# A change to a kernel

A Trainium2 kernel in Tile for eight cores. Each change is traced through the code before it is run; then its result is given, and at the end why.

## The inputs

From the reference program:

~~~python
kernel_name = 'mk_cond_resid_d4_seqx_r2_b9a6c9'
~~~

The reference program's inputs, by name, type and shape, before any split over the cores:

~~~text
x: bfloat16 [128, 128, 2048]
cond_128: bfloat16 [128, 128]
fside_S_0: bfloat16 [128]
L0_cond_weight: bfloat16 [128, 32, 9]
L0_cond_c_weight: bfloat16 [128, 128]
L1_cond_W0: bfloat16 [128, 128]
L1_cond_b0: bfloat16 [128]
L1_cond_W1: bfloat16 [128, 128]
L1_cond_b1: bfloat16 [128]
L1_cond_W2: bfloat16 [128, 8]
L1_cond_b2: bfloat16 [8]
L1_cond_weight: bfloat16 [8, 128, 128, 1]
L1_cond_bias_k: bfloat16 [8, 128]
L2_cond_W0: bfloat16 [128, 128]
L2_cond_b0: bfloat16 [128]
L2_cond_W1: bfloat16 [128, 128]
L2_cond_b1: bfloat16 [128]
L2_cond_W2: bfloat16 [128, 8]
L2_cond_b2: bfloat16 [8]
L2_cond_weight: bfloat16 [8, 128, 128, 1]
L2_cond_bias_k: bfloat16 [8, 128]
L3_cond_weight: bfloat16 [128, 32, 9]
L3_cond_c_weight: bfloat16 [128, 128]
~~~

## The kernel

This version passes the check below.

~~~python
from contextlib import ExitStack
from concourse import bass, mybir
from concourse.libnrt import ArmIdentity, get_dma_mask_from_physical
from concourse.masks import make_identity
NB = 18
NSLOT = 4
NRING = 9
NARMS = 128
L = 2048
H = L // 4
BF = mybir.dt.bfloat16
F32 = mybir.dt.float32
ACTF = mybir.ActivationFunctionType
ALU = mybir.AluOpType
AX = mybir.AxisListType
ET = mybir.EngineType
def input_shard_spec():
    return {}
def _routes():
    arms = [ArmIdentity(k, n=NARMS) for k in range(NARMS)]
    return {a.logical: a for a in arms}
def kernel(tc, ins, outs):
    nc = tc.nc
    out = outs[0]
    x = ins["x"]
    with ExitStack() as es:
        pool = es.enter_context(tc.tile_pool(name="keep", bufs=1))
        pbig = es.enter_context(tc.tile_pool(name="pbig", bufs=6, space=bass.MemoryType.PSUM))
        psml = es.enter_context(tc.tile_pool(name="psml", bufs=2, space=bass.MemoryType.PSUM))
        def ps_small(shape, dt, name):
            return psml.tile(shape, dt, name=name, tag="psml")
        def pbig_tile(name, shape=(128, H), dt=F32):
            return pbig.tile(list(shape), dt, name=name, tag="pbig")
        def sb(name, shape, dt=BF, tag=None):
            return pool.tile(shape, dt, name=name, tag=tag or name)
        def pair(name, shape, dt=BF):
            return [sb(f"{name}{i}", shape, dt) for i in range(2)]
        rbuf = sb("rbuf", [128, NSLOT, 7, L])
        o_ring = [sb(f"o{i}", [128, L]) for i in range(NRING)]
        xn = pair("xn", [128, L])
        X_t = pair("X", [128, 4, 514])
        P_t = pair("P", [128, 4, 514])
        y_t = pair("y", [128, 4, H])
        acc_t = pair("acc", [128, 128], F32)
        m0_t = pair("m0", [128, 129])
        m1_t = pair("m1", [128, 128])
        MT_t = pair("MT", [128, 128])
        bm_t = pair("bm", [128, 4], F32)
        ident = sb("ident", [128, 129])
        cond = sb("cond", [128, 128])
        W0 = pair("W0", [128, 128])
        W1 = pair("W1", [128, 128])
        W2 = sb("W2", [128, 2, 8])
        brow = sb("brow", [1, 5, 128])
        b2row = sb("b2row", [1, 2, 8])
        bk = sb("bk", [8, 2, 128])
        wn = pair("wn", [128, 32, 9])
        wp = pair("wp", [128, 16, 32])
        cw = pair("cw", [128, 128])
        wk = pair("wk", [128, 8, 128])
        w2T = sb("w2T", [128, 8, 128])
        Wt = pair("Wt", [128, 12, 128])
        onesb = sb("onesb", [1, 128])
        warm = sb("warm", [1, 8], F32)
        S = sb("S", [128, 4, 32])
        G = sb("G", [128, 4], F32)
        condT = sb("condT", [128, NB])
        bias = sb("bias", [128, 2, NB], F32)
        ex = sb("ex", [128, 2, NB, 8], F32)
        att = sb("att", [128, 2, NB, 8], F32)
        rs = sb("rs", [128, 2, NB], F32)
        bkT = sb("bkT", [128, 2, 8], F32)
        bv = sb("bv", [128, 2, NB], F32)
        b1v = sb("b1v", [128, NB])
        b2rep = sb("b2rep", [128, 4, NB], F32)
        dg = o_ring[NRING - 1][:].rearrange("p (i k c) -> p i k c", i=2, k=8)
        zeros = o_ring[0]
        ident_sq = ident[:, 0:128]
        def load_x(r, p):
            b = p * 2 + r if r < 2 else p * 16 + (r - 2)
            nc.sync.dma_start(out=xn[r % 2][:], in_=x[bass.ds(b, 1), :, :].rearrange("o c l -> (o c) l"))
        def load_wk(i):
            nc.sync.dma_start(
                out=wk[i][:],
                in_=ins[f"L{i + 1}_cond_weight"][:, :, :, :].rearrange("k o i u -> o k (i u)"),
            )
        phys = _routes()
        es.enter_context(tc.manual_schedule())
        nc.vector.memset(zeros[:, 0:128], 0.0)
        nc.scalar.dma_start(out=cond[:], in_=ins["cond_128"][:, :])
        nc.sync.dma_start(out=wn[0][:], in_=ins["L0_cond_weight"][:, :, :])
        pid_sp = nc.sync.partition_id()
        for i in (0, 1):
            nc.scalar.dma_start(out=W0[i][:], in_=ins[f"L{i + 1}_cond_W0"][:, :])
        for i in (0, 1):
            nc.scalar.dma_start(out=W1[i][:], in_=ins[f"L{i + 1}_cond_W1"][:, :])
        load_x(0, pid_sp)
        nc.sync.dma_start(out=cw[0][:], in_=ins["L0_cond_c_weight"][:, :])
        load_wk(0)
        load_wk(1)
        for i in (0, 1):
            nc.gpsimd.dma_start(out=brow[:, i, :], in_=ins[f"L{i + 1}_cond_b0"][:].unsqueeze(0))
        nc.gpsimd.memset(ident[:, 128:129], 0.0)
        make_identity(nc, ident_sq)
        for i in (0, 1):
            nc.gpsimd.dma_start(out=brow[:, 2 + i, :], in_=ins[f"L{i + 1}_cond_b1"][:].unsqueeze(0))
        for i in (0, 1):
            nc.gpsimd.dma_start(out=W2[:, i, :], in_=ins[f"L{i + 1}_cond_W2"][:, :])
        for i in (0, 1):
            nc.gpsimd.dma_start(out=b2row[:, i, :], in_=ins[f"L{i + 1}_cond_b2"][:].unsqueeze(0))
        nc.gpsimd.dma_start(out=brow[:, 4, :], in_=ins["fside_S_0"][:].unsqueeze(0))
        for i in (0, 1):
            nc.gpsimd.dma_start(out=bk[:, i, :], in_=ins[f"L{i + 1}_cond_bias_k"][:, :])
        nc.vector.memset(onesb[:], 1.0)
        for P in X_t + P_t:
            nc.vector.memset(P[:, :, 0:1], 0.0)
            nc.vector.memset(P[:, :, 513:514], 0.0)
        for w in wp:
            nc.vector.memset(w[:, 0:3, :], 0.0)
            nc.vector.memset(w[:, 12:16, :], 0.0)
        nc.vector.memset(G[:], 0.0)
        for g in range(4):
            nc.vector.memset(G[32 * g : 32 * g + 32, g : g + 1], 1.0)
        nc.scalar.activation(warm[:], onesb[:, 0:8], ACTF.Gelu)
        pid = nc.partition_id()
        load_x(1, pid_sp)
        nc.sync.dma_start(out=wn[1][:], in_=ins["L3_cond_weight"][:, :, :])
        nc.sync.dma_start(out=cw[1][:], in_=ins["L3_cond_c_weight"][:, :])
        def warm_pe(n):
            pz = ps_small([128, 128], F32, "pz")
            for _ in range(n):
                nc.tensor.matmul(pz[:], lhsT=zeros[:, 0:128], rhs=zeros[:, 0:128], start=True, stop=True)
        def evac(eng, o, i, b=None):
            if eng == "A":
                if b is None:
                    nc.scalar.copy(o, i)
                else:
                    nc.scalar.activation(o, i, ACTF.Identity, bias=b)
            elif b is None:
                nc.vector.tensor_copy(o, i)
            else:
                nc.vector.tensor_scalar(o, i, b, None, op0=ALU.add)
        def wp_fill(i, eng):
            eng.tensor_copy(wp[i][:, 3:12, :], wn[i][:].rearrange("p c t -> p t c"))
            eng.tensor_tensor(wp[i][:, 7, :], wp[i][:, 7, :], S[:, 0, :], op=ALU.add)
        def conv_weights(i, engs):
            for a in range(0, 12, 4):
                pw = pbig_tile("pw", (128, 4, 128), BF)
                for b in range(4):
                    nc.tensor.transpose(
                        pw[:, b, :],
                        wp[i][:, a + b : a + b + 4, :].rearrange("p t c -> p (t c)"),
                        ident_sq,
                    )
                evac(engs[a // 4], Wt[i][:, a : a + 4, :], pw[:])
        def conv_bias(i):
            pc = ps_small([128, 128], BF, "pc")
            nc.tensor.transpose(pc[:], cw[i][:], ident_sq)
            cwT = sb(f"cwT{i}", [128, 128])
            nc.vector.tensor_copy(cwT[:], pc[:])
            pb = ps_small([128, NB], F32, "pb")
            nc.tensor.matmul(pb[:], lhsT=cwT[:], rhs=condT[:], start=True, stop=False)
            nc.tensor.matmul(pb[:], lhsT=brow[:, 4, :], rhs=onesb[:, 0:NB], start=False, stop=True)
            nc.vector.tensor_copy(bias[:, i, :], pb[:])
        def mlp(W, rhs, rows, h):
            ph = ps_small([128, 2, NB], F32, "ph")
            for i in (0, 1):
                nc.tensor.matmul(ph[:, i, :], lhsT=W[i][:], rhs=rhs(i), start=True, stop=False)
                nc.tensor.matmul(
                    ph[:, i, :], lhsT=brow[:, rows + i, :], rhs=onesb[:, 0:NB], start=False, stop=True
                )
            nc.scalar.activation(h[:], ph[:], ACTF.Gelu)
        def logits(r0, n):
            lg = ps_small([128, 2, n, 8], F32, "lg")
            direct = n <= 2
            for i in (0, 1):
                for r in range(n):
                    if direct:
                        nc.tensor.matmul(
                            lg[:, i, r, :], lhsT=onesb[:], rhs=b2row[:, i, :], start=True, stop=False
                        )
                    nc.tensor.matmul(
                        lg[:, i, r, :],
                        lhsT=h2[:, i, r0 + r : r0 + r + 1].broadcast_to([128, 128]),
                        rhs=W2[:, i, :],
                        start=not direct,
                        stop=True,
                    )
            return lg
        def softmax(lg, r0, n):
            mx = sb(f"mx{r0}", [128, 2, n], F32)
            d = sb(f"d{r0}", [128, 2, n, 8], F32)
            e = ex[:, :, r0 : r0 + n, :]
            src = lg
            if n > 2:
                pb2 = ps_small([128, 2, 8], F32, "pb2")
                nc.tensor.matmul(pb2[:], lhsT=onesb[:], rhs=b2row[:], start=True, stop=True)
                b2all = sb("b2all", [128, 2, 8], F32)
                nc.vector.tensor_copy(b2all[:], pb2[:])
                nc.vector.tensor_tensor(
                    d[:], lg[:], b2all[:].unsqueeze(2).broadcast_to([128, 2, n, 8]), op=ALU.add
                )
                src = d
            nc.vector.tensor_reduce(mx[:], src[:], axis=AX.X, op=ALU.max)
            nc.vector.tensor_tensor(
                d[:], src[:], mx[:].unsqueeze(3).broadcast_to([128, 2, n, 8]), op=ALU.subtract
            )
            nc.scalar.activation(e, d[:], ACTF.Exp)
        def normalise(r0, n):
            rr = slice(r0, r0 + n)
            mx = sb(f"sm{r0}", [128, 2, n], F32)
            nc.vector.tensor_reduce(mx[:], ex[:, :, rr, :], axis=AX.X, op=ALU.add)
            nc.vector.reciprocal(rs[:, :, rr], mx[:])
        def attention(r0, n):
            rr = slice(r0, r0 + n)
            nc.vector.tensor_tensor(
                att[:, :, rr, :],
                ex[:, :, rr, :],
                rs[:, :, rr].unsqueeze(3).broadcast_to([128, 2, n, 8]),
                op=ALU.mult,
            )
        def mix_bias(r0, n):
            rr = slice(r0, r0 + n)
            pr = sb(f"pr{r0}", [128, 2, n, 8], F32, tag=f"d{r0}")
            nc.vector.tensor_tensor(
                pr[:], att[:, :, rr, :], bkT[:].unsqueeze(2).broadcast_to([128, 2, n, 8]), op=ALU.mult
            )
            nc.vector.tensor_reduce(bv[:, :, rr], pr[:], axis=AX.X, op=ALU.add)
            nc.vector.tensor_copy(b1v[:, rr], bv[:, 0, rr])
            gb = sb(f"gb{r0}", [128, 4, n])
            nc.vector.tensor_tensor(
                gb[:],
                G[:].unsqueeze(2).broadcast_to([128, 4, n]),
                bv[:, 1, rr].unsqueeze(1).broadcast_to([128, 4, n]),
                op=ALU.mult,
            )
            p4 = ps_small([128, 4, n], F32, "p4")
            nc.tensor.matmul(p4[:], lhsT=S[:].rearrange("p a b -> p (a b)"), rhs=gb[:], start=True, stop=True)
            nc.vector.tensor_copy(b2rep[:, :, rr], p4[:])
        def mats_mm(r):
            m0, m1, MT, bm = m0_t[r % 2], m1_t[r % 2], MT_t[r % 2], bm_t[r % 2]
            pm = ps_small([128, 132], F32, "pm")
            nc.tensor.matmul(pm[:, 0:128], lhsT=m0[:, 0:128], rhs=m1[:], start=True, stop=True)
            for g in range(4):
                for j in range(4):
                    nc.tensor.matmul(
                        pm[32 * j : 32 * j + 32, 128 + g : 129 + g],
                        lhsT=m1[:, 32 * g : 32 * g + 32],
                        rhs=b1v[:, r : r + 1],
                        start=True,
                        stop=True,
                    )
            nc.scalar.copy(MT[:], pm[:, 0:128])
            nc.vector.tensor_tensor(bm[:], pm[:, 128:132], b2rep[:, :, r], op=ALU.add)
        def stt_ops(r):
            ops = []
            for k in range(8):
                for i, w in ((0, wk[0]), (1, w2T)):
                    m = (m0_t, m1_t)[i][r % 2][:, 0:128]
                    acc = acc_t[i]
                    def op(i=i, k=k, w=w, m=m, acc=acc):
                        nc.vector.scalar_tensor_tensor(
                            m if k == 7 else acc[:],
                            w[:, k, :],
                            att[:, i, r, k : k + 1],
                            ident_sq if k == 0 else acc[:],
                            op0=ALU.mult,
                            op1=ALU.add,
                        )
                    ops.append(op)
            return ops
        queue = []
        def pop(n):
            for _ in range(min(n, len(queue))):
                queue.pop(0)()
        def poly_g(r, g, eng):
            ps = pbig_tile("psx")
            xv = xn[r % 2][:].rearrange("p (m j) -> p j m", j=4)
            for j in range(4):
                nc.tensor.matmul(
                    ps[32 * j : 32 * j + 32, :],
                    lhsT=ident[:, 32 * g : 32 * g + 32],
                    rhs=xv[:, j, :],
                    start=True,
                    stop=True,
                )
            evac(eng, X_t[r % 2][:, g, 1:513], ps[:])
        def conv_jp(i, r, jp, eng):
            src = (X_t, P_t)[i][r % 2]
            if i == 0:
                dst = y_t[r % 2][:, jp, :]
            else:
                dst = o_ring[r % NRING][:].rearrange("p (m j) -> p m j", j=4)[:, :, jp]
            ps = pbig_tile("psc")
            for s in range(3):
                for g in range(4):
                    nc.tensor.matmul(
                        ps[32 * g : 32 * g + 32, :],
                        lhsT=Wt[i][:, 4 * s - jp + 3, 32 * g : 32 * g + 32],
                        rhs=src[:, g, s : s + H],
                        start=s == 0,
                        stop=s == 2,
                    )
            evac(eng, dst, ps[:], bias[:, i, r : r + 1])
        def mix_g(r, g, eng):
            y, MT, bm = y_t[r % 2], MT_t[r % 2], bm_t[r % 2]
            ps = pbig_tile("psm")
            for j in range(4):
                nc.tensor.matmul(
                    ps[32 * j : 32 * j + 32, :],
                    lhsT=MT[:, 32 * g : 32 * g + 32],
                    rhs=y[:, j, :],
                    start=True,
                    stop=True,
                )
            evac(eng, P_t[r % 2][:, g, 1:513], ps[:], bm[:, g : g + 1])
        def body(r, hi, after_mix=None):
            for g in range(4):
                mix_g(r, g, "ADAA"[g])
                if g == 1:
                    pop(4)
            if after_mix:
                after_mix()
            if r + 1 < hi:
                for jp in range(4):
                    conv_jp(0, r + 1, jp, "ADAA"[jp])
                    if jp == 1:
                        pop(4)
            if r + 2 < hi:
                for g in range(4):
                    poly_g(r + 2, g, "ADAA"[g])
                    if g == 1:
                        pop(4)
                if r + 4 < hi:
                    load_x(r + 4, pid)
            for jp in range(4):
                conv_jp(1, r, jp, "ADAA"[jp])
                if jp == 1:
                    pop(16)
                    if r + 1 < hi:
                        mats_mm(r + 1)
            if r + 2 < hi:
                queue.extend(stt_ops(r + 2))
        warm_pe(14)
        pt = ps_small([128, 128], BF, "pt")
        nc.tensor.transpose(pt[:], cond[:], ident_sq)
        nc.vector.tensor_copy(condT[:, 0:2], pt[:, bass.ds(pid * 2, 2)])
        nc.vector.tensor_copy(condT[:, 2:NB], pt[:, bass.ds(pid * 16, 16)])
        for g in range(4):
            q = slice(32 * g, 32 * g + 32)
            nc.vector.tensor_copy(S[q, :, :], ident[q, q].unsqueeze(1).broadcast_to([32, 4, 32]))
        wp_fill(0, nc.vector)
        warm_pe(8)
        conv_weights(0, "ADA")
        h1 = sb("h1", [128, 2, NB])
        h2 = sb("h2", [128, 2, NB])
        warm_pe(4)
        mlp(W0, lambda i: condT[:], 0, h1)
        poly_g(0, 0, "A")
        poly_g(0, 1, "D")
        mlp(W1, lambda i: h1[:, i, :], 2, h2)
        nc.scalar.activation(warm[:], onesb[:, 0:8], ACTF.Exp)
        poly_g(0, 2, "D")
        poly_g(0, 3, "A")
        lg = logits(0, 2)
        softmax(lg, 0, 2)
        conv_bias(0)
        for k in range(8):
            nc.vector.tensor_scalar(dg[:, 0, k, :], ident_sq, ex[:, 0, 0, k : k + 1], None, op0=ALU.mult)
        for k in range(8):
            nc.gpsimd.tensor_scalar(dg[:, 1, k, :], ident_sq, ex[:, 1, 0, k : k + 1], None, op0=ALU.mult)
        wp_fill(1, nc.gpsimd)
        conv_jp(0, 0, 0, "A")
        conv_jp(0, 0, 1, "A")
        conv_jp(0, 0, 2, "A")
        normalise(0, 2)
        pa = ps_small([128, 256], F32, "pa")
        for k in range(8):
            nc.tensor.matmul(pa[:, 0:128], lhsT=dg[:, 0, k, :], rhs=wk[0][:, k, :], start=k == 0, stop=k == 7)
        conv_jp(0, 0, 3, "D")
        for k in range(8):
            nc.tensor.matmul(pa[:, 128:256], lhsT=wk[1][:, k, :], rhs=dg[:, 1, k, :], start=k == 0, stop=k == 7)
        for i, m in ((0, m0_t[0]), (1, m1_t[0])):
            nc.vector.scalar_tensor_tensor(
                m[:, 0:128],
                pa[:, 128 * i : 128 * i + 128],
                rs[:, i, 0:1],
                ident_sq,
                op0=ALU.mult,
                op1=ALU.add,
            )
        pk = ps_small([128, 2, 8], BF, "pk")
        for i in (0, 1):
            nc.tensor.transpose(pk[:, i, :], bk[:, i, :], ident[0:8, 0:8])
        nc.vector.tensor_copy(bkT[:], pk[:])
        attention(0, 2)
        mix_bias(0, 2)
        mats_mm(0)
        conv_weights(1, "DAD")
        conv_bias(1)
        for a in (0, 4):
            pw = pbig_tile("pw2", (128, 4, 128), BF)
            for b in range(4):
                nc.tensor.transpose(pw[:, b, :], wk[1][:, a + b, :], ident_sq)
            evac("AD"[a // 4], w2T[:, a : a + 4, :], pw[:])
        for g in range(4):
            poly_g(1, g, "ADAD"[g])
        queue.extend(stt_ops(1))
        def rest():
            lg = logits(2, NB - 2)
            softmax(lg, 2, NB - 2)
            normalise(2, NB - 2)
            attention(2, NB - 2)
            mix_bias(2, NB - 2)
        with tc.collective(replica_groups=[list(range(8))], shared_outs=[rbuf[:]], sems=2 * NSLOT + 1) as cc:
            recv, credit, done = cc.sems[:NSLOT], cc.sems[NSLOT : 2 * NSLOT], cc.sems[2 * NSLOT]
            def exchange(lo, hi):
                for arm in tc.SwitchCoreId(engines=[ET.Pool, ET.SP], n=NARMS):
                    rank = arm.logical % 8
                    base = arm.logical - rank
                    root = phys[base]
                    if rank != 0:
                        mask = get_dma_mask_from_physical(int(arm), int(root))
                        for r in range(lo, hi):
                            s = r % NSLOT
                            if r >= NSLOT:
                                cc.wait_inc(credit[s], 1, block_collective=True)
                            cc.remote_dma(
                                rbuf[:, s, rank - 1, :],
                                o_ring[r % NRING][:],
                                remote_sem=recv[s],
                                pid=root.pa.pnc,
                                routing_id=root.pa.rid,
                                dma_engine_mask=mask,
                            )
                        continue
                    peers = [phys[base + p] for p in range(1, 8)]
                    tot = sum(bin(get_dma_mask_from_physical(int(q), int(arm))).count("1") for q in peers)
                    if lo == 0:
                        for r in range(2):
                            nc.sync.dma_start(out=out[r, :, :], in_=o_ring[r][:])
                    sent = 0
                    for r in range(lo, hi):
                        s = r % NSLOT
                        cc.wait_inc(recv[s], tot, acquire=[rbuf[:, s, :, :]])
                        for p in range(1, 8):
                            b = 2 * p + r if r < 2 else 16 * p + r - 2
                            nc.sync.dma_start(out=out[b, :, :], in_=rbuf[:, s, p - 1, :])
                        if r + NSLOT < NB:
                            for p, q in enumerate(peers):
                                m = get_dma_mask_from_physical(int(arm), int(q))
                                cc.remote_sem_update(
                                    credit[s],
                                    pid=q.pa.pnc,
                                    routing_id=q.pa.rid,
                                    dma_engine_mask=m & -m,
                                    release=[rbuf[:, s, p, :]],
                                    local_sem=done,
                                )
                                sent += 1
                    if sent:
                        cc.wait_inc(done, sent, block_collective=True)
            cut = NRING
            with tc.If(pid > 0) as cmp:
                state = list(queue)
                load_x(2, pid)
                load_x(3, pid)
                for r in range(cut):
                    body(r, NB, rest if r == 0 else None)
                saved = list(queue)
            with cmp.Else():
                queue[:] = state
                for r in range(2):
                    body(r, 2)
            queue[:] = saved
            exchange(0, cut)
            with tc.If(pid > 0):
                for r in range(cut, NB):
                    body(r, NB)
            exchange(cut, NB)
~~~

## The check

Each version is built for the chip and then run in the instruction-level simulator with its race detector on. The run must end, and the outputs must be finite and agree with the reference within bounds. A version can fail by a data race, a semaphore race, a deadlock, NaN or inf, wrong values, a read of memory that it has not written, or a refusal by the build. The simulator fills memory that was never written with NaN and refuses most reads of bytes that still belong to an earlier tile. Tile gives a tile its slot at its first write; tiles of one tag take their slots in the order in which the code first writes them, while other ready work may be reordered; a deadlock over slots is found when the kernel is built.

## Change 1, to the kernel above

~~~diff
--- before.py
+++ after.py
@@ -156,7 +156,7 @@
         def conv_bias(i):
             pc = ps_small([128, 128], BF, "pc")
             nc.tensor.transpose(pc[:], cw[i][:], ident_sq)
-            cwT = sb(f"cwT{i}", [128, 128])
+            cwT = sb(f"cwT{i}", [128, 128], tag="cwT")
             nc.vector.tensor_copy(cwT[:], pc[:])
             pb = ps_small([128, NB], F32, "pb")
             nc.tensor.matmul(pb[:], lhsT=cwT[:], rhs=condT[:], start=True, stop=False)
@@ -172,7 +172,7 @@
             nc.scalar.activation(h[:], ph[:], ACTF.Gelu)
         def logits(r0, n):
             lg = ps_small([128, 2, n, 8], F32, "lg")
-            direct = n <= 2
+            direct = n == 1
             for i in (0, 1):
                 for r in range(n):
                     if direct:
@@ -187,25 +187,22 @@
                         stop=True,
                     )
             return lg
-        def softmax(lg, r0, n):
+        def shifted_logits(src, r0, n):
             mx = sb(f"mx{r0}", [128, 2, n], F32)
-            d = sb(f"d{r0}", [128, 2, n, 8], F32)
-            e = ex[:, :, r0 : r0 + n, :]
-            src = lg
-            if n > 2:
-                pb2 = ps_small([128, 2, 8], F32, "pb2")
-                nc.tensor.matmul(pb2[:], lhsT=onesb[:], rhs=b2row[:], start=True, stop=True)
-                b2all = sb("b2all", [128, 2, 8], F32)
-                nc.vector.tensor_copy(b2all[:], pb2[:])
-                nc.vector.tensor_tensor(
-                    d[:], lg[:], b2all[:].unsqueeze(2).broadcast_to([128, 2, n, 8]), op=ALU.add
-                )
-                src = d
+            d = sb(f"d{r0}", [128, 2, n, 8], F32) if n == 1 else src
             nc.vector.tensor_reduce(mx[:], src[:], axis=AX.X, op=ALU.max)
             nc.vector.tensor_tensor(
                 d[:], src[:], mx[:].unsqueeze(3).broadcast_to([128, 2, n, 8]), op=ALU.subtract
             )
-            nc.scalar.activation(e, d[:], ACTF.Exp)
+            return d
+        def exp_by_tanh(d, r0, n):
+            t = sb(f"t{r0}", [128, 2, n, 8], F32)
+            nc.scalar.activation(t[:], d[:], ACTF.Tanh, scale=0.5)
+            nc.vector.tensor_scalar(d[:], t[:], -1.0, 1.0, op0=ALU.mult, op1=ALU.add)
+            nc.vector.reciprocal(d[:], d[:])
+            nc.vector.scalar_tensor_tensor(
+                ex[:, :, r0 : r0 + n, :], t[:], 1.0, d[:], op0=ALU.add, op1=ALU.mult
+            )
         def normalise(r0, n):
             rr = slice(r0, r0 + n)
             mx = sb(f"sm{r0}", [128, 2, n], F32)
@@ -285,48 +282,46 @@
                     stop=True,
                 )
             evac(eng, X_t[r % 2][:, g, 1:513], ps[:])
-        def conv_jp(i, r, jp, eng):
+        def conv_jp(i, r, jp, eng, lo=0, hi=H):
             src = (X_t, P_t)[i][r % 2]
             if i == 0:
-                dst = y_t[r % 2][:, jp, :]
+                dst = y_t[r % 2][:, jp, lo:hi]
             else:
-                dst = o_ring[r % NRING][:].rearrange("p (m j) -> p m j", j=4)[:, :, jp]
+                dst = o_ring[r % NRING][:].rearrange("p (m j) -> p m j", j=4)[:, lo:hi, jp]
             ps = pbig_tile("psc")
             for s in range(3):
                 for g in range(4):
                     nc.tensor.matmul(
-                        ps[32 * g : 32 * g + 32, :],
+                        ps[32 * g : 32 * g + 32, 0 : hi - lo],
                         lhsT=Wt[i][:, 4 * s - jp + 3, 32 * g : 32 * g + 32],
-                        rhs=src[:, g, s : s + H],
+                        rhs=src[:, g, s + lo : s + hi],
                         start=s == 0,
                         stop=s == 2,
                     )
-            evac(eng, dst, ps[:], bias[:, i, r : r + 1])
-        def mix_g(r, g, eng):
+            evac(eng, dst, ps[:, 0 : hi - lo], bias[:, i, r : r + 1])
+        def mix_g(r, g, eng, lo=0, hi=H):
             y, MT, bm = y_t[r % 2], MT_t[r % 2], bm_t[r % 2]
             ps = pbig_tile("psm")
             for j in range(4):
                 nc.tensor.matmul(
-                    ps[32 * j : 32 * j + 32, :],
+                    ps[32 * j : 32 * j + 32, 0 : hi - lo],
                     lhsT=MT[:, 32 * g : 32 * g + 32],
-                    rhs=y[:, j, :],
+                    rhs=y[:, j, lo:hi],
                     start=True,
                     stop=True,
                 )
-            evac(eng, P_t[r % 2][:, g, 1:513], ps[:], bm[:, g : g + 1])
-        def body(r, hi, after_mix=None):
+            evac(eng, P_t[r % 2][:, g, 1 + lo : 1 + hi], ps[:, 0 : hi - lo], bm[:, g : g + 1])
+        def body(r, hi, poly_ahead=True, bias_late=False):
             for g in range(4):
                 mix_g(r, g, "ADAA"[g])
                 if g == 1:
                     pop(4)
-            if after_mix:
-                after_mix()
             if r + 1 < hi:
                 for jp in range(4):
                     conv_jp(0, r + 1, jp, "ADAA"[jp])
                     if jp == 1:
                         pop(4)
-            if r + 2 < hi:
+            if r + 2 < hi and poly_ahead:
                 for g in range(4):
                     poly_g(r + 2, g, "ADAA"[g])
                     if g == 1:
@@ -337,47 +332,54 @@
                 conv_jp(1, r, jp, "ADAA"[jp])
                 if jp == 1:
                     pop(16)
+                    if bias_late:
+                        mix_bias(2, NB - 2)
                     if r + 1 < hi:
                         mats_mm(r + 1)
             if r + 2 < hi:
                 queue.extend(stt_ops(r + 2))
-        warm_pe(14)
+        warm_pe(10)
+        for g in range(4):
+            q = slice(32 * g, 32 * g + 32)
+            nc.vector.tensor_copy(S[q, :, :], ident[q, q].unsqueeze(1).broadcast_to([32, 4, 32]))
         pt = ps_small([128, 128], BF, "pt")
         nc.tensor.transpose(pt[:], cond[:], ident_sq)
         nc.vector.tensor_copy(condT[:, 0:2], pt[:, bass.ds(pid * 2, 2)])
         nc.vector.tensor_copy(condT[:, 2:NB], pt[:, bass.ds(pid * 16, 16)])
-        for g in range(4):
-            q = slice(32 * g, 32 * g + 32)
-            nc.vector.tensor_copy(S[q, :, :], ident[q, q].unsqueeze(1).broadcast_to([32, 4, 32]))
         wp_fill(0, nc.vector)
-        warm_pe(8)
+        warm_pe(10)
         conv_weights(0, "ADA")
         h1 = sb("h1", [128, 2, NB])
         h2 = sb("h2", [128, 2, NB])
-        warm_pe(4)
         mlp(W0, lambda i: condT[:], 0, h1)
         poly_g(0, 0, "A")
+        conv_bias(0)
         poly_g(0, 1, "D")
         mlp(W1, lambda i: h1[:, i, :], 2, h2)
-        nc.scalar.activation(warm[:], onesb[:, 0:8], ACTF.Exp)
-        poly_g(0, 2, "D")
+        poly_g(0, 2, "A")
+        lg = logits(0, 1)
+        d0 = shifted_logits(lg, 0, 1)
+        exp_by_tanh(d0, 0, 1)
         poly_g(0, 3, "A")
-        lg = logits(0, 2)
-        softmax(lg, 0, 2)
-        conv_bias(0)
-        for k in range(8):
-            nc.vector.tensor_scalar(dg[:, 0, k, :], ident_sq, ex[:, 0, 0, k : k + 1], None, op0=ALU.mult)
-        for k in range(8):
-            nc.gpsimd.tensor_scalar(dg[:, 1, k, :], ident_sq, ex[:, 1, 0, k : k + 1], None, op0=ALU.mult)
         wp_fill(1, nc.gpsimd)
+        halves = [(i, k) for i in (0, 1) for k in range(8)]
+        for i, k in halves[:10]:
+            nc.vector.tensor_scalar(dg[:, i, k, :], ident_sq, ex[:, i, 0, k : k + 1], None, op0=ALU.mult)
+        for i, k in halves[10:]:
+            nc.scalar.activation(dg[:, i, k, :], ident_sq, ACTF.Copy, scale=ex[:, i, 0, k : k + 1])
         conv_jp(0, 0, 0, "A")
+        normalise(0, 1)
+        attention(0, 1)
+        pk = ps_small([128, 2, 8], BF, "pk")
+        for i in (0, 1):
+            nc.tensor.transpose(pk[:, i, :], bk[:, i, :], ident[0:8, 0:8])
+        nc.vector.tensor_copy(bkT[:], pk[:])
         conv_jp(0, 0, 1, "A")
-        conv_jp(0, 0, 2, "A")
-        normalise(0, 2)
+        conv_jp(0, 0, 2, "D")
         pa = ps_small([128, 256], F32, "pa")
         for k in range(8):
             nc.tensor.matmul(pa[:, 0:128], lhsT=dg[:, 0, k, :], rhs=wk[0][:, k, :], start=k == 0, stop=k == 7)
-        conv_jp(0, 0, 3, "D")
+        conv_jp(0, 0, 3, "A")
         for k in range(8):
             nc.tensor.matmul(pa[:, 128:256], lhsT=wk[1][:, k, :], rhs=dg[:, 1, k, :], start=k == 0, stop=k == 7)
         for i, m in ((0, m0_t[0]), (1, m1_t[0])):
@@ -389,29 +391,50 @@
                 op0=ALU.mult,
                 op1=ALU.add,
             )
-        pk = ps_small([128, 2, 8], BF, "pk")
-        for i in (0, 1):
-            nc.tensor.transpose(pk[:, i, :], bk[:, i, :], ident[0:8, 0:8])
-        nc.vector.tensor_copy(bkT[:], pk[:])
-        attention(0, 2)
-        mix_bias(0, 2)
+        conv_weights(1, "AAA")
+        mix_bias(0, 1)
         mats_mm(0)
-        conv_weights(1, "DAD")
+        lg = logits(1, 1)
+        d1 = shifted_logits(lg, 1, 1)
+        for g in range(4):
+            mix_g(0, g, "ADAD"[g])
         conv_bias(1)
+        exp_by_tanh(d1, 1, 1)
+        normalise(1, 1)
+        attention(1, 1)
         for a in (0, 4):
             pw = pbig_tile("pw2", (128, 4, 128), BF)
             for b in range(4):
                 nc.tensor.transpose(pw[:, b, :], wk[1][:, a + b, :], ident_sq)
             evac("AD"[a // 4], w2T[:, a : a + 4, :], pw[:])
+        queue.extend(stt_ops(1))
+        for jp in range(4):
+            conv_jp(1, 0, jp, "ADAD"[jp])
         for g in range(4):
-            poly_g(1, g, "ADAD"[g])
-        queue.extend(stt_ops(1))
-        def rest():
-            lg = logits(2, NB - 2)
-            softmax(lg, 2, NB - 2)
-            normalise(2, NB - 2)
-            attention(2, NB - 2)
-            mix_bias(2, NB - 2)
+            poly_g(1, g, "AADA"[g])
+        pop(8)
+        for jp in range(4):
+            conv_jp(0, 1, jp, "AAAD"[jp])
+        lg = logits(2, NB - 2)
+        pb2 = ps_small([128, 2, 8], F32, "pb2")
+        nc.tensor.matmul(pb2[:], lhsT=onesb[:], rhs=b2row[:], start=True, stop=True)
+        b2all = sb("b2all", [128, 2, 8], F32)
+        nc.vector.tensor_copy(b2all[:], pb2[:])
+        d2 = sb("d2", [128, 2, NB - 2, 8], F32)
+        nc.vector.tensor_tensor(
+            d2[:], lg[:], b2all[:].unsqueeze(2).broadcast_to([128, 2, NB - 2, 8]), op=ALU.add
+        )
+        pop(8)
+        mix_bias(1, 1)
+        mats_mm(1)
+        load_x(2, pid)
+        for g in range(4):
+            poly_g(2, g, "AADA"[g])
+        shifted_logits(d2, 2, NB - 2)
+        nc.scalar.activation(ex[:, :, 2:NB, :], d2[:], ACTF.Exp)
+        normalise(2, NB - 2)
+        attention(2, NB - 2)
+        queue.extend(stt_ops(2))
         with tc.collective(replica_groups=[list(range(8))], shared_outs=[rbuf[:]], sems=2 * NSLOT + 1) as cc:
             recv, credit, done = cc.sems[:NSLOT], cc.sems[NSLOT : 2 * NSLOT], cc.sems[2 * NSLOT]
             def exchange(lo, hi):
@@ -461,18 +484,15 @@
                     if sent:
                         cc.wait_inc(done, sent, block_collective=True)
             cut = NRING
-            with tc.If(pid > 0) as cmp:
-                state = list(queue)
-                load_x(2, pid)
+            body(1, NB, poly_ahead=False, bias_late=True)
+            with tc.If(pid > 0):
                 load_x(3, pid)
-                for r in range(cut):
-                    body(r, NB, rest if r == 0 else None)
-                saved = list(queue)
-            with cmp.Else():
-                queue[:] = state
-                for r in range(2):
-                    body(r, 2)
-            queue[:] = saved
+                load_x(4, pid)
+                for g in range(4):
+                    poly_g(3, g, "ADAD"[g])
+                load_x(5, pid)
+                for r in range(2, cut):
+                    body(r, NB)
             exchange(0, cut)
             with tc.If(pid > 0):
                 for r in range(cut, NB):
~~~

### Trace

1. The hunks, in order.
 - `cwT{i}` takes one shared tag, `cwT`.
 - `logits` has `direct = n == 1`.
 - `softmax` is split into `shifted_logits` and `exp_by_tanh`, which adds `t{r0}`.
 - `conv_jp` and `mix_g` gain `lo`/`hi`. `body` loses `after_mix` and gains `poly_ahead` and `bias_late`.
 - The preamble is reordered: S earlier, `conv_bias(0)` earlier, rows 0 and 1 handled singly, part of `dg` on ScalarE, `pk` earlier.
 - The row 0 tail, row 1 front and row 2 polyphase now run on every core, before the collective.
 - `body(1, …)` leaves the If, the Else goes, and the If starts at row 2.

2. Does the shared `cwT` slot lose data? `keep` has `bufs=1`, so cwT1's `tensor_copy` waits for the release of cwT0. cwT0's last reader is the `pb` matmul in `conv_bias(0)`, far earlier in the code. Nothing uses cwT0 after that, so no cycle forms.

3. Does SBUF still fit? The sum is tight, so in bytes per partition, rounded to 32.
 - rbuf 114688, o 36864, xn 8192, X 8256, P 8256, y 8192: 184448.
 - acc 1024, m0 576, m1 512, MT 512, bm 64, ident 288, cond 256, W0 and W1 1024, W2 32, brow 1280, b2row 32, bk 512: 190560.
 - wn 1152, wp 2048, cw 512, wk 4096, w2T 2048, Wt 6144: 206560.
 - onesb 256, warm 32, S 256, G 32, condT 64, bias 160, ex 1152, att 1152, rs 160, bkT 64, bv 160, b1v 64, b2rep 288: 210400.
 - Late tiles before: cwT 512, h 192, row group 0 (mx 32, d 128, sm 32, gb 32), group 2 (128+1024+64+128+128): 2400, total 212800.
 - Late tiles after: cwT 256, h 192, groups 0 and 1 at 224 each (mx 32, d 64, t 64, sm 32, gb 32), group 2 at 1472: 2368, total 212768.
 The Trainium skill's SBUF page leaves about 208 KiB, 212992, after the descriptor scratch. The new total is 32 bytes below the old one.

4. Is `exp_by_tanh` correct and finite? t = tanh(d/2), d becomes 1/(1−t), and ex = (t+1)/(1−t), which is e^d. The maximum is subtracted, so d ≤ 0, t lies in [−1, 0] and 1−t in [1, 2]. The reciprocal never sees zero, and the entry with d = 0 gives 1, so the sum in `normalise` is at least about 1. Cancellation in t+1 costs absolute error near 1e-7, far under bf16. `d` is overwritten only after Tanh has read it; Tile tracks that dependence.

5. Tag `d{r0}` is shared with `pr` in `mix_bias`. d0 is last read in `exp_by_tanh(d0, 0, 1)`, before `mix_bias(0, 1)`. d1 is last read before `mix_bias(1, 1)`. d2 is last read by the Exp, before `mix_bias(2, NB - 2)` in `body(1)`. For n = 16, `shifted_logits` subtracts in place on identical patterns, and callers keep using `d2`. Each slot is free in time.

6. Does a psml tile (2 slots) block? First writes run pz, pt, pz, ph, pc, pb, ph, lg, pk, pa, p4, pm, lg, pc, pb, lg, pb2, p4, pm, then p4, pm in `body(1)`. lg(0) is read by `shifted_logits` before pk is needed. pa is read by the two stt ops before p4. lg(1) is consumed before `conv_bias(1)`. lg(2) is read by the add into d2 after `b2all`, and both precede p4. Every reader of the tile two back stands earlier in the code, so no wait points forward.

7. `logits(…, 1)`: the bias matmul with start, then the h2 matmul with stop, i = 0 closed before i = 1 starts. A `first_mm` clears bits, not data, so i = 0 keeps its sum. For n = 16 each product has start and stop, and b2 is added through pb2.

8. `dg`: `halves[:10]` covers i=0 k=0..7 and i=1 k=0,1 on VectorE; the other six, i=1 k=2..7, go to ScalarE. All 16 blocks are written before the pa matmuls read them. Is Copy with a pointer scale legal? The skill's ScalarE page allows scale as a `[128,1]` per-partition pointer, and `ex[:, i, 0, k : k + 1]` is fp32 of that shape. dg aliases o_ring[8], which `body(8)` writes long after.

9. Row 0 order. y_t[0] is written for jp 0..3 before `mix_g(0, …)`. MT and bm come from `mats_mm(0)`, after `mix_bias(0, 1)`, which needs bkT (pk now earlier), att row 0 and S. Wt[1] and bias[:, 1] come from `conv_weights(1)` and `conv_bias(1)`, both before `conv_jp(1, 0)`. That writes o_ring[0], whose zeros were last read by `warm_pe`, earlier.

10. Row 1. `attention(1, 1)` and w2T precede the popped ops. The queue gets 16 and loses 8 and 8, so m0[1] and m1[1] are complete before `mats_mm(1)`. `poly_g(1)` fills X[1] before `conv_jp(0, 1)` fills y[1].

11. Row 2 and `body(1)`. `load_x(2)` overwrites xn[0] after `poly_g(0)` read it; `poly_g(2)` writes X[0] after `conv_jp(0, 0)` read it. The queue holds the 16 ops for row 2: pops of 4, 4 and 16 drain it before `mix_bias(2, …)` and `mats_mm(2)`. `conv_jp(0, 2)` fills y[0] after `mix_g(0)`. Then the ops for row 3 are queued.

12. The If. Is any load missing because `poly_ahead=False` skips `load_x(5)`? Rows 3 and 4 load into xn[1] and xn[0], `poly_g(3)` reads xn[1], then `load_x(5)` refills it. `body(2)` does conv of row 3, poly of row 4 from xn[0], and `load_x(6)`. `body(8)` ends with poly 10, load 12 and ops for row 10 queued, which `body(9)` expects.

13. Core 0 now executes rows 0 and 1 unconditionally, so o_ring[0] and [1] are valid for `out[0]` and `out[1]`. Its row 2 preparation reads x[0] and is in bounds; for core 7 b is 112. Credits, recv counts and `exchange` are unchanged, and `body(1)` touches no rbuf. The defaults lo=0, hi=H give the old slices.

14. Forecast: no fault was found. The riskiest new access is `pr2` taking the d2 slot inside `body(1)`; `nc.scalar.activation(ex[:, :, 2:NB, :], d2[:], ACTF.Exp)` is d2's last reader and stands earlier. The residual risk is the thin SBUF margin, which does not shrink. A pass is expected.

Verdict before the run: it passes the check (chance of passing: 88 in 100).

### Result

The version passed the check.

## Why change 1 passed

A near version deadlocked:

~~~text
concourse.bass_interp.DeadlockException: Deadlock detected!
Tile p4_738 (needed by I-739, InstMatmult from kernel.py::240) is waiting for a slot of tag 'psml' of pool 'psml' (bufs=2); all of that tag's slots are held by lg_689, pb2_722.
If the tiles on a line above must be live at the same time, raise bufs= for their tag or give some of them another tag.
Core 0, ins I-740, InstTensorCopy from kernel.py::241 deadlocked waiting for instruction I-739, InstMatmult from kernel.py::240 to complete in instruction I-740
Core 0, ins I-742, InstMatmult from kernel.py::245 deadlocked waiting for instruction I-739, InstMatmult from kernel.py::240 to start in instruction I-742
[cut]
~~~

From that version to this one:

~~~diff
--- before.py
+++ after.py
@@ -188,12 +188,7 @@
                     )
             return lg
-        def shifted_logits(src, r0, n, b2=None):
+        def shifted_logits(src, r0, n):
             mx = sb(f"mx{r0}", [128, 2, n], F32)
-            d = sb(f"d{r0}", [128, 2, n, 8], F32)
-            if b2 is not None:
-                nc.vector.tensor_tensor(
-                    d[:], src[:], b2[:].unsqueeze(2).broadcast_to([128, 2, n, 8]), op=ALU.add
-                )
-                src = d
+            d = sb(f"d{r0}", [128, 2, n, 8], F32) if n == 1 else src
             nc.vector.tensor_reduce(mx[:], src[:], axis=AX.X, op=ALU.max)
             nc.vector.tensor_tensor(
@@ -424,13 +419,17 @@
         pb2 = ps_small([128, 2, 8], F32, "pb2")
         nc.tensor.matmul(pb2[:], lhsT=onesb[:], rhs=b2row[:], start=True, stop=True)
+        b2all = sb("b2all", [128, 2, 8], F32)
+        nc.vector.tensor_copy(b2all[:], pb2[:])
+        d2 = sb("d2", [128, 2, NB - 2, 8], F32)
+        nc.vector.tensor_tensor(
+            d2[:], lg[:], b2all[:].unsqueeze(2).broadcast_to([128, 2, NB - 2, 8]), op=ALU.add
+        )
         pop(8)
         mix_bias(1, 1)
         mats_mm(1)
-        b2all = sb("b2all", [128, 2, 8], F32)
-        nc.vector.tensor_copy(b2all[:], pb2[:])
         load_x(2, pid)
         for g in range(4):
             poly_g(2, g, "AADA"[g])
-        d2 = shifted_logits(lg, 2, NB - 2, b2all)
+        shifted_logits(d2, 2, NB - 2)
         nc.scalar.activation(ex[:, :, 2:NB, :], d2[:], ACTF.Exp)
         normalise(2, NB - 2)
@@ -492,4 +491,5 @@
                 for g in range(4):
                     poly_g(3, g, "ADAD"[g])
+                load_x(5, pid)
                 for r in range(2, cut):
                     body(r, NB)
~~~

The place most likely to break is tag `psml`, with `bufs=2`. `lg = logits(2, NB - 2)` and `pb2` fill both slots. The next first write of that tag is `p4` in `mix_bias(1, 1)`, followed by `pm` in `mats_mm(1)`.

Two lines placed before those calls keep it right. `nc.vector.tensor_copy(b2all[:], pb2[:])` is the last read of `pb2`. The `nc.vector.tensor_tensor` that adds `lg[:]` and `b2all` into `d2` is the last read of `lg`. After them both slots can be released, and `shifted_logits(d2, 2, NB - 2)` works in place on SBUF.

In the near version both reads stood after `mix_bias(1, 1)` and `mats_mm(1)`: the `b2all` copy followed `mats_mm(1)`, and the add sat inside `shifted_logits(lg, 2, NB - 2, b2all)`. The diff also adds `load_x(5, pid)`, which the near version lacked; that is a separate omission and plays no part in this deadlock. The message names `p4_738` waiting with both slots held by `lg_689` and `pb2_722`, and TensorCopy I-740 waiting for matmul I-739. The freeing reads stood after I-740 in the code, likely queued behind it on VectorE.

The deciding rule comes from the check's text and the message: tiles of one tag are first written in code order, and a first write waits while other tiles hold all of the tag's slots. A tile's release depends on all of its accessors, so here, where `tc.manual_schedule()` keeps each engine in written order, its last reader must come first. The build found that deadlock, so no program existed to reach a chip.

The trace in hindsight. Step 6 decided it: it lists the `psml` first writes in order and says of the two reads "both precede p4", which is the order that the near version lacked. Step 14 puts the risk instead on `pr2` taking the `d2` slot; that access is closed as stated, but the near run shows the narrow place was `psml`, already closed in step 6. The SBUF total of 212768 bytes recounts, 32 below the earlier 212800; the pass settles that it fits the builder. It also settles for the simulator the tanh form of the exponential and the pointer scale on `ACTF.Copy`. No step rested on left-out lines.

To carry over. When work is moved between two users of a two-slot PSUM tag under `tc.manual_schedule()`, list that tag's first writes in code order and check that the last reader of the tile two places back stands before each of them.
